# A change to a kernel

A Trainium2 kernel in raw Bass. Each change is traced through the code before it is run; then its result is given, and at the end why.

## The inputs

From the reference program:

~~~python
kernel_name = 'mk_flamingo_gated_d1_seqx_r4_4e5f4d'
~~~

The reference program's inputs, by name, type and shape:

~~~text
x: float32 [8, 256, 512]
ctx_2048: float32 [8, 256, 512]
mask_BxS2_bk0: bool [8, 256]
g_xattn: float32 [1]
g_ffn: float32 [1]
L0_ffn_w_router: float32 [8, 512]
L0_ffn_w_gate: float32 [8, 192, 512]
L0_ffn_w_up: float32 [8, 192, 512]
L0_ffn_w_down: float32 [8, 512, 192]
~~~

## The kernel

This version passes the check below. Parts that the changes do not touch are left out, as marked.

~~~python
import concourse.bass as bass
from concourse import mybir
from concourse.alu_op_type import AluOpType as ALU
from contextlib import ExitStack
B, S, D = 8, 256, 512
T = B * S
E, I = 8, 192
NTK = 16
NT = 39
NTP = 40
KC = 4
DW = 520
ROWS = T + 128
NWG = 24
NU = NWG + 2 * E
NST = 3
EPS = 1e-5
SCALE = float(D) ** -0.5
def flamingo(nc, x, ctxn, ctxt, mask, gates, wr, wgu, wd1, wd2, cst, cstb, out):
    fp32 = mybir.dt.float32
    f32r = mybir.dt.float32r
    bf16 = mybir.dt.bfloat16
    i32 = mybir.dt.int32
    u32 = mybir.dt.uint32
    ACT = mybir.ActivationFunctionType
    AX = mybir.AxisListType
    x2s = nc.dram_tensor("x2s", [ROWS, DW], fp32, kind="Internal").ap()
    ctx = ExitStack()
    with ctx:
        def sb(name, shape, dt=fp32, where=None):
            return (where or ctx).enter_context(nc.sbuf_tensor(name, shape, dt))
        def pb(name):
            return ctx.enter_context(nc.psum_tensor(name, [128, 512], fp32))
        def sem(name):
            return ctx.enter_context(nc.semaphore(name))
# ... lines 36 to 42 left out
        CS = sb("CS", [128, 446])
        ident = CS[:, 0:128]
        io128 = CS[:, 128:256]
        tv = CS[:, 256:272]
        io8 = CS[:, 272:304].rearrange("p (i k e) -> p i k e", i=2, k=2)
# ... lines 48 to 51 left out
        rcol = CS[:, 338:339]
# ... lines 53 to 56 left out
        CB = sb("CB", [128, 264], bf16)
        tri = CB[:, 0:128]
        onesb = CB[:, 128:256]
        idb = CB[0:B, 256:264]
        WR = sb("WR", [128, KC, E])
        MV = sb("MV", [128, 4, 16])
        rs1 = sb("rs1", [128, 16])
        rs2 = sb("rs2", [128, 16])
        mv1 = sb("mv1", [128, 16, 2])
        mv2 = sb("mv2", [128, 16, 2])
        st = sb("st", [128, 2, 6])
        nmx = sb("nmx", [128, 16])
        rsum = sb("rsum", [128, 16])
        rinv = sb("rinv", [128, 16])
        GB = sb("GB", [128, 10])
        comb = sb("comb", [128, 16, E])
        Rn = sb("Rn", [128, 9, 2, E], bf16)
        MS = sb("MS", [128, 8, 2, E], bf16)
        IXI = sb("IXI", [128, NTP], i32)
        EJ = sb("EJ", [128, NTP, E])
        ER = sb("ER", [1, NTP], i32)
        a = ExitStack()
        X = sb("X", [128, 3, 2, D], where=a)
        CT = sb("CT", [128, 2, KC, S], where=a)
        CX = sb("CX", [128, 2, 2, D], where=a)
        XL = sb("XL", [128, D], where=a)
        XLT = sb("XLT", [128, 2, KC, 128], where=a)
        P = sb("P", [128, 2, S], where=a)
        PT = sb("PT", [128, 2, 2, 128], where=a)
        Y2 = sb("Y2", [128, 2, D], where=a)
        Y2T = sb("Y2T", [128, KC, 128], where=a)
        WS = sb("WS", [128, NST, 512], where=a)
        TA = sb("TA", [128, 4, 128], f32r, where=a)
        TB = sb("TB", [128, 4, 128], f32r, where=a)
        Z = Y2[:].rearrange("p i d -> p (i d)")[:, 0:DW]
# ... lines 92 to 98 left out
        L = sb("L", [128, 2, E], where=a)
        mx = sb("mx", [128, 2, 8], where=a)
        ix = sb("ix", [128, 2, 8], u32, where=a)
        ixf = sb("ixf", [128, 2, 2], where=a)
        dd = sb("dd", [128, 2, 1], where=a)
        e2 = sb("e2", [128, 2, 1], where=a)
        den = sb("den", [128, 2, 1], where=a)
        cc = sb("cc", [128, 2, 2], where=a)
        OH = sb("OH", [128, 2, 2, E], where=a)
        pbs = sb("pbs", [128, 2, E], where=a)
        pr = sb("pr", [128, 2, 2, E], where=a)
        sl = sb("sl", [128, 2, 2], where=a)
        Qi = sb("Qi", [128, 2, 2], i32, where=a)
        Qf = sb("Qf", [128, 2, 2], where=a)
        rr = sb("rr", [128, 2, 2], where=a)
# ... lines 114 to 120 left out
        selE = sb("selE", [128, NTP, E], bf16, where=a)
        eq8 = lte[:, 1, :]
        Tsb = sb("Tsb", [128, 128], where=a)
        zz = sb("zz", [128, NTP], where=a)
        a.close()
        b_ = ExitStack()
        NX = 3
        XG = sb("XG", [128, NX, DW], where=b_)
        XTh = sb("XTh", [128, 2, KC, 128], f32r, where=b_)
        XTl = sb("XTl", [128, 2, KC, 128], f32r, where=b_)
        SG = sb("SG", [128, 2, I], where=b_)
        H = sb("H", [128, 2, 256], where=b_)
        HTh = sb("HTh", [128, 2, 2, 128], f32r, where=b_)
        HTl = sb("HTl", [128, 2, 2, 128], f32r, where=b_)
        YT = sb("YT", [128, 3, D], where=b_)
        cj8 = sb("cj8", [128, 2, E], where=b_)
        cj = sb("cj", [128, 4], where=b_)
        b_.close()
        A0, A1, S0, S1, PO, PL, PC, PTB = [pb(n) for n in ("A0", "A1", "S0", "S1", "PO", "PL", "PC", "PTB")]
        SC = [S0, S1]
# ... lines 141 to 145 left out
        s_ws = [sem(f"s_ws{i}") for i in range(NST)]
        s_z = sem("s_z")
        s_zd = sem("s_zd")
        s_d = sem("s_d")
# ... lines 150 to 154 left out
        s_st1 = sem("s_st1")
        s_rs1 = sem("s_rs1")
        s_xl = sem("s_xl")
        s_t1 = sem("s_t1")
        s_xt = sem("s_xt")
        s_sc = sem("s_sc")
        s_mx = sem("s_mx")
# ... lines 162 to 166 left out
        s_st2 = sem("s_st2")
        s_rs2 = sem("s_rs2")
        s_y2 = sem("s_y2")
        s_t2 = sem("s_t2")
# ... lines 171 to 182 left out
        s_wl = sem("s_wl")
        s_so = sem("s_so")
        s_sy = [sem(f"s_sy{i}") for i in range(2)]
# ... lines 186 to 190 left out
        s_ixi = sem("s_ixi")
# ... lines 192 to 209 left out
        block = ctx.enter_context(nc.Block())
        def wunit(u):
            if u < NWG:
                return wgu[u], WGhf[:, 512 * u:512 * u + 512]
            e, second = (u - NWG) // 2, (u - NWG) % 2
            if second:
                return wd2[e], WD2[:, e, :]
            return wd1[e], WD1h[:, e, :]
        def units(s):
            return range(min(NU, 5 * s // 2), min(NU, 5 * (s + 1) // 2))
        STEPS = NTK + 6
        @block.sync
        def _(sp):
            sp.dma_start(CS[:, :], cst).then_inc(s_c, 16)
            sp.dma_start(X[:, 0, :, :], x[0]).then_inc(s_x[0], 16)
            sp.dma_start(mrow[:], mask).then_inc(s_m, 16)
            sp.dma_start(gr[:, :], gates).then_inc(s_m, 16)
            def loadx(b):
                if b >= 3:
                    sp.wait_ge(s_so, 16 * (b - 2))
                sp.dma_start(X[:, b % 3, :, :], x[b]).then_inc(s_x[b % 3], 16)
            def load(b):
                if b >= 2:
                    sp.wait_ge(s_sc, 2 * (b - 1))
                sp.dma_start(CT[:, b % 2, :, :], ctxt[b]).then_inc(s_ct[b % 2], 16)
                if b >= 2:
                    sp.wait_ge(s_pv, 2 * (b - 1))
                sp.dma_start(CX[:, b % 2, :, :], ctxn[b]).then_inc(s_cx[b % 2], 16)
            load(0)
            sp.dma_start(CB[:, :], cstb).then_inc(s_c, 16)
            sp.dma_start(WR[:, :, :], wr).then_inc(s_c, 16)
            loadx(1)
            load(1)
            loadx(2)
            sp.wait_ge(s_z, 1)
            sp.dma_start(x2s[T:ROWS, :], Z).then_inc(s_zd, 16)
            sp.dma_start(out[T:ROWS, :], Z[:, 0:D]).then_inc(s_zd, 16)
            for s in range(STEPS + 2):
                for u in units(s):
                    if u >= NST:
                        sp.wait_ge(s_wl, u - NST + 1)
                    sp.dma_start(WS[:, u % NST, :], wunit(u)[0]).then_inc(s_ws[u % NST], 16)
                t = s - 2
                if 0 <= t < NTK and t % 2 == 1:
                    b = t // 2
                    sp.wait_ge(s_x2, t + 1)
                    sp.dma_start(out[b * S:(b + 1) * S, :].rearrange("(p i) d -> p i d", i=2),
                                 X[:, b % 3, :, :]).then_inc(s_so, 16)
                t = s - 3
                if 0 <= t < NTK:
                    b, i = t // 2, t % 2
                    sp.wait_ge(s_y2, t + 1)
                    sp.dma_start(x2s[b * S:(b + 1) * S, 0:D].rearrange("(p i) d -> p i d", i=2)[:, i, :],
                                 Y2[:, t % 2, :]).then_inc(s_sy[t % 2], 16)
                    if i == 1 and b + 3 < B:
                        loadx(b + 3)
                if s >= 3 and (s - 3) % 2 == 0 and (s - 3) // 2 + 2 < B:
                    load((s - 3) // 2 + 2)
                if s >= 8 and s % 2 == 0 and (s - 8) // 2 < B:
                    b = (s - 8) // 2
                    sp.wait_ge(s_cb, b + 1)
                    sp.dma_start(x2s[b * S:(b + 1) * S, D:DW].rearrange("(p i) d -> p i d", i=2),
                                 comb[:, 2 * b:2 * b + 2, :]).then_inc(s_scb, 16)
        @block.gpsimd
        def _(pool):
# ... lines 275 to 277 left out
            def settle():
                if last[0]:
                    pool.wait_ge(*last[0])
            def rstd(mv, k, rs, s_in, s_out):
                last[0] = (s_out, k + 1)
                pool.wait_ge(s_in, k + 1)
                pool.tensor_tensor(out=rs[:, k:k + 1], in0=mv[:, k, 1:2], in1=mhalf, op=ALU.pow).then_inc(s_out, 1)
            def lo(u):
                pool.wait_ge(s_wh, u + 1)
                hi = wunit(u)[1]
                p = slice(0, 128)
                if u < NWG:
                    dst = WGlf[:, 512 * u:512 * u + 512]
                elif (u - NWG) % 2 == 0:
                    dst = WD1l[:, (u - NWG) // 2, :]
                else:
                    p = slice(64, 128)
                    dst = hi
                    settle()
                pool.tensor_tensor(out=dst[p], in0=WS[p, u % NST, :], in1=hi[p].bitcast(fp32),
                                   op=ALU.subtract).then_inc(s_wl, 1)
                last[0] = (s_wl, u + 1)
                if p.start:
                    settle()
            rstd(mv1, 0, rs1, s_st1, s_rs1)
            for s in range(STEPS):
                us = list(units(s))
                if s + 1 < NTK:
                    rstd(mv1, s + 1, rs1, s_st1, s_rs1)
                if us:
                    lo(us[0])
                if 0 <= s - 2 < NTK:
                    rstd(mv2, s - 2, rs2, s_st2, s_rs2)
                for u in us[1:]:
                    lo(u)
            pool.wait_ge(s_ixi, 1)
            pool.wait_ge(s_zd, 32)
            pool.wait_ge(s_sy[0], 16 * 8)
            pool.wait_ge(s_sy[1], 16 * 8)
            pool.wait_ge(s_scb, 16 * 8)
            pool.wait_ge(s_so, 16 * 8)
            def gather(j):
                if j >= NX:
                    pool.wait_ge(s_tx, j - NX + 1)
                    pool.wait_ge(s_cj, j - NX + 1)
                pool.indirect_dma_start(out=XG[:, j % NX, :], out_offset=None, in_=x2s,
                                        in_offset=bass.IndirectOffsetOnAxis(ap=IXI[:, j:j + 1], axis=0))\
                    .then_inc(s_g[j % NX], 16)
            for j in range(NX):
                gather(j)
            for j in range(NT):
# ... lines 329 to 334 left out
                if j + NX < NT:
                    gather(j + NX)
            pool.wait_ge(s_add, 16 * NT)
        @block.scalar
        def _(act):
            act.wait_ge(s_m, 32)
            act.activation(gt[:, :], gr[:, :], ACT.Tanh).then_inc(s_gt, 1)
            def ev1(k):
                act.wait_ge(s_t1, k + 1)
                if k >= 2:
                    act.wait_ge(s_sc, k - 1)
                act.activation(XLT[:, k % 2, :, :], A0[:, :].rearrange("p (k c) -> p k c", k=KC), ACT.Copy)\
                    .then_inc(s_xt, 1)
            def exp(k):
                act.wait_ge(s_mx, k + 1)
                if k >= 2:
                    act.wait_ge(s_tp, k - 1)
                act.activation(P[:, k % 2, :], SC[k % 2][:, 0:S], ACT.Exp, bias=nmx[:, k:k + 1], scale=SCALE,
                               accum_out=rsum[:, k:k + 1]).then_inc(s_ex, 1)
            def evp(k):
                act.wait_ge(s_tp, k + 1)
                if k >= 2:
                    act.wait_ge(s_pv, k - 1)
                act.activation(PT[:, k % 2, :, :], SC[k % 2][:, 256:512].rearrange("p (k c) -> p k c", k=2),
                               ACT.Copy).then_inc(s_pt, 1)
            def ev2(k):
                act.wait_ge(s_t2, k + 1)
                if k >= 1:
                    act.wait_ge(s_rt, k)
                act.activation(Y2T[:, :, :], A1[:, :].rearrange("p (k c) -> p k c", k=KC), ACT.Copy)\
                    .then_inc(s_y2t, 1)
            def hi(u):
                act.wait_ge(s_ws[u % NST], 16 * (u // NST + 1))
                act.activation(wunit(u)[1], WS[:, u % NST, :], ACT.Copy).then_inc(s_wh, 1)
            for s in range(STEPS):
                us = list(units(s))
                if 0 <= s - 2 < NTK:
                    evp(s - 2)
                if s < NTK:
                    ev1(s)
                if us:
                    hi(us[0])
                if 0 <= s - 1 < NTK:
                    exp(s - 1)
                for u in us[1:]:
                    hi(u)
                if 0 <= s - 3 < NTK:
                    ev2(s - 3)
                if s >= 6 and s % 2 == 0 and (s - 6) // 2 < B:
                    b = (s - 6) // 2
                    act.wait_ge(s_dd, b + 1)
                    if b:
                        act.wait_ge(s_cb, b)
                    act.activation(e2[:, :, :], dd[:, :, :], ACT.Exp).then_inc(s_e2, 1)
            act.wait_ge(s_ejp, 1)
            act.activation(EJ[:, :, :], PL[:, 0:NTP * E].rearrange("p (j e) -> p j e", e=E), ACT.Copy)\
                .then_inc(s_ej, 1)
            def xhi(j):
                act.wait_ge(s_tx, j + 1)
                if j >= 2:
                    act.wait_ge(s_gu, j - 1)
                act.activation(XTh[:, j % 2, :, :], (A0, A1)[j % 2][:, :].rearrange("p (k c) -> p k c", k=KC),
                               ACT.Copy).then_inc(s_xh, 1)
            def silu(j):
                act.wait_ge(s_gu, j + 1)
                if j >= 2:
                    act.wait_ge(s_h, j - 1)
                act.activation(SG[:, j % 2, :], SC[j % 2][:, 0:I], ACT.Silu).then_inc(s_sg, 1)
            def hhi(j):
                act.wait_ge(s_th, j + 1)
                if j >= 2:
                    act.wait_ge(s_dn, j - 1)
                act.activation(HTh[:, j % 2, :, :], (PC, PTB)[j % 2][:, 0:256].rearrange("p (k c) -> p k c", k=2),
                               ACT.Copy).then_inc(s_hh, 1)
            def yev(j):
                act.wait_ge(s_dn, j + 1)
                act.wait_ge(s_cj, j + 1)
                if j >= 3:
                    act.wait_ge(s_add, 16 * (j - 2))
                act.activation(YT[:, j % 3, :], (PO, PL)[j % 2][:, :], ACT.Copy, scale=cj[:, j % 4:j % 4 + 1])\
                    .then_inc(s_y, 1)
            xhi(0)
            for j in range(NT + 1):
                if j + 1 < NT:
                    xhi(j + 1)
                if j < NT:
                    silu(j)
                if j >= 1:
                    yev(j - 1)
                if j < NT:
                    hhi(j)
        @block.vector
        def _(dve):
            chain = [0]
            def link(ins):
                chain[0] += 1
                ins.then_inc(s_d, 1)
                dve.wait_ge(s_d, chain[0])
            link(dve.memset(Rn[:, 0, 0, :], 0.0))
            link(dve.memset(gv[:, :], 0.0))
            dve.wait_ge(s_c, 48)
            dve.wait_ge(s_m, 32)
            def stats(src, mv, k, s_out):
                link(dve.bn_stats(st[:, k % 2, :], src))
                link(dve.bn_aggr(mv[:, k, :], st[:, k % 2, :]))
                dve.tensor_scalar(mv[:, k, 1:2], mv[:, k, 1:2], EPS, None, ALU.add).then_inc(s_out, 1)
            def st1(k):
                if k % 2 == 0:
                    dve.wait_ge(s_x[(k // 2) % 3], 16 * (k // 6 + 1))
                stats(X[:, (k // 2) % 3, k % 2, :], mv1, k, s_st1)
            def xln(k):
                dve.wait_ge(s_rs1, k + 1)
                if k:
                    dve.wait_ge(s_t1, k)
                dve.tensor_scalar(XL[:, :], X[:, (k // 2) % 3, k % 2, :], mv1[:, k, 0:1], rs1[:, k:k + 1],
                                  ALU.subtract, ALU.mult).then_inc(s_xl, 1)
            def rowmax(k):
                dve.wait_ge(s_sc, k + 1)
                link(dve.reduce_max(nmx[:, k:k + 1], SC[k % 2][:, 0:S], AX.X))
                dve.tensor_scalar(nmx[:, k:k + 1], nmx[:, k:k + 1], -SCALE, None, ALU.mult).then_inc(s_mx, 1)
            def x2(k):
                dve.wait_ge(s_ex, k + 1)
                link(dve.reciprocal(rinv[:, k:k + 1], rsum[:, k:k + 1]))
                link(dve.tensor_tensor(rinv[:, k:k + 1], rinv[:, k:k + 1], GB[:, k // 2:k // 2 + 1], ALU.mult))
                dve.wait_ge(s_pv, k + 1)
                xt = X[:, (k // 2) % 3, k % 2, :]
                dve.scalar_tensor_tensor(out=xt, in0=PO[:, :], scalar=rinv[:, k:k + 1], in1=xt,
                                         op0=ALU.mult, op1=ALU.add).then_inc(s_x2, 1)
                dve.wait_ge(s_x2, k + 1)
                stats(xt, mv2, k, s_st2)
            def x2ln(k):
                dve.wait_ge(s_rs2, k + 1)
                if k == 0:
                    dve.wait_ge(s_zd, 32)
                if k >= 2:
                    dve.wait_ge(s_t2, k - 1)
                    dve.wait_ge(s_sy[k % 2], 16 * (k // 2))
                dve.tensor_scalar(Y2[:, k % 2, :], X[:, (k // 2) % 3, k % 2, :], mv2[:, k, 0:1], rs2[:, k:k + 1],
                                  ALU.subtract, ALU.mult).then_inc(s_y2, 1)
            def route1(b):
                dve.wait_ge(s_rt, 2 * b + 2)
                dve.tensor_copy(L[:, :, :], PL[:, 0:16].rearrange("p (i e) -> p i e", i=2)).then_inc(s_lc, 1)
                dve.wait_ge(s_lc, b + 1)
                for i in range(2):
                    link(dve.max(out=mx[:, i, :], in_=L[:, i, :]))
                for i in range(2):
                    link(dve.max_index(out=ix[:, i, :], in_max=mx[:, i, :], in_values=L[:, i, :]))
                if b:
                    dve.wait_ge(s_e2, b)
                dve.tensor_tensor(dd[:, :, :], mx[:, :, 1:2], mx[:, :, 0:1], ALU.subtract).then_inc(s_dd, 1)
                link(dve.tensor_copy(ixf[:, :, :], ix[:, :, 0:2]))
                link(dve.tensor_tensor(OH[:, :, :, :], io8, ixf[:, :, :].unsqueeze(3).to_broadcast([128, 2, 2, E]),
                                       ALU.is_equal))
                link(dve.tensor_tensor(MS[:, b, :, :], OH[:, :, 0, :], OH[:, :, 1, :], ALU.add))
                if b:
                    link(dve.tensor_tensor(Rn[:, b, 0, :], Rn[:, b - 1, 1, :], MS[:, b - 1, 1, :], ALU.add))
                dve.tensor_tensor(Rn[:, b, 1, :], Rn[:, b, 0, :], MS[:, b, 0, :], ALU.add).then_inc(s_ms, 1)
                dve.wait_ge(s_ms, b + 1)
                if b == B - 1:
                    dve.tensor_tensor(Rn[:, B, 0, :], Rn[:, b, 1, :], MS[:, b, 1, :], ALU.add).then_inc(s_ms, 1)
            def route2(b):
                dve.wait_ge(s_cum, b + 1)
                dve.tensor_tensor(pbs[:, :, :], PC[:, 0:16].rearrange("p (i e) -> p i e", i=2), eb16, ALU.add)\
                    .then_inc(s_cr, 1)
                dve.wait_ge(s_cr, b + 1)
                link(dve.tensor_tensor(pr[:, :, :, :], OH[:, :, :, :],
                                       pbs[:, :, :].unsqueeze(2).to_broadcast([128, 2, 2, E]), ALU.mult))
                link(dve.reduce_sum(sl[:, :, :], pr[:, :, :, :], AX.X))
                link(dve.tensor_scalar(Qi[:, :, :], sl[:, :, :], 1.0 / 128, -0.49609375, ALU.mult, ALU.add))
                link(dve.tensor_copy(Qf[:, :, :], Qi[:, :, :]))
                link(dve.scalar_tensor_tensor(out=rr[:, :, :], in0=Qf[:, :, :], scalar=-128.0, in1=sl[:, :, :],
                                              op0=ALU.mult, op1=ALU.add))
                if b:
                    dve.wait_ge(s_tab, b)
                for i in range(2):
                    for k in range(2):
                        n = 2 * i + k
                        dve.tensor_scalar(TA[:, n, :], io128, Qf[:, i, k:k + 1], None, ALU.is_equal)
                        last = dve.tensor_scalar(TB[:, n, :], io128, rr[:, i, k:k + 1],
                                                 tv[:, 2 * b + i:2 * b + i + 1], ALU.is_equal, ALU.mult)
                last.then_inc(s_oh, 1)
                dve.wait_ge(s_e2, b + 1)
                link(dve.tensor_scalar(den[:, :, :], e2[:, :, :], 1.0, None, ALU.add))
                link(dve.reciprocal(cc[:, :, 0:1], den[:, :, :]))
                link(dve.tensor_tensor(cc[:, :, 1:2], cc[:, :, 0:1], e2[:, :, :], ALU.mult))
                link(dve.tensor_scalar(cc[:, :, :], cc[:, :, :], GB[:, 8:9], None, ALU.mult))
                link(dve.tensor_tensor(pr[:, :, :, :], OH[:, :, :, :],
                                       cc[:, :, :].unsqueeze(3).to_broadcast([128, 2, 2, E]), ALU.mult))
                dve.tensor_tensor(comb[:, 2 * b:2 * b + 2, :], pr[:, :, 0, :], pr[:, :, 1, :], ALU.add)\
                    .then_inc(s_cb, 1)
                dve.wait_ge(s_cb, b + 1)
            st1(0)
            link(dve.tensor_scalar(mbf, mrow[:, :], 1e30, -1e30, ALU.mult, ALU.add))
            link(dve.tensor_reduce(va[:, :], mrow[:, :], AX.X, ALU.max))
            dve.tensor_scalar(mb[:, :], mbf, va[:, 0:1], None, ALU.mult).then_inc(s_mb, 1)
            dve.wait_ge(s_gt, 1)
            link(dve.tensor_scalar(gv[:, 0:8], ident[0:B, 0:B], va[:, 0:1], gt[:, 0:1], ALU.mult, ALU.mult))
            dve.tensor_scalar(gv[:, 8:9], ident[0:B, 0:1], gt[:, 1:2], None, ALU.mult).then_inc(s_gv, 1)
            xln(0)
            dve.wait_ge(s_gb, 1)
            dve.tensor_copy(GB[:, :], PC[:, 0:10]).then_inc(s_gbc, 1)
            dve.wait_ge(s_gbc, 1)
            for s in range(STEPS):
                if 0 <= s - 3 < NTK:
                    x2ln(s - 3)
                if s + 1 < NTK:
                    st1(s + 1)
                if 0 <= s - 1 < NTK:
                    rowmax(s - 1)
                if s + 1 < NTK:
                    xln(s + 1)
                if s >= 6 and s % 2 == 0 and (s - 6) // 2 < B:
                    route1((s - 6) // 2)
                if s >= 7 and s % 2 == 1 and (s - 7) // 2 < B:
                    route2((s - 7) // 2)
                if 0 <= s - 2 < NTK:
                    x2(s - 2)
            dve.wait_ge(s_cnt, 1)
            link(dve.tensor_scalar(nti[:, :], PC[:, 0:8], 1.0 / 128, 0.49609375, ALU.mult, ALU.add))
            link(dve.tensor_copy(ntf[:, :], nti[:, :]))
# ... lines 555 to 562 left out
            dve.tensor_tensor(selE[:, :, :], sel[:, :].unsqueeze(2).to_broadcast([128, NTP, E]),
                              eq8.unsqueeze(1).to_broadcast([128, NTP, E]), ALU.mult).then_inc(s_sel, 1)
            dve.wait_ge(s_ixp, 1)
            link(dve.tensor_scalar(zz[:, :], PC[:, 0:NTP], 0.0, rcol, ALU.is_equal, ALU.mult))
            dve.scalar_tensor_tensor(out=IXI[:, :], in0=PC[:, 0:NTP], scalar=float(T), in1=zz[:, :],
                                     op0=ALU.add, op1=ALU.add).then_inc(s_ixi, 1)
            dve.wait_ge(s_erp, 1)
            dve.tensor_copy(ER[:, :], PO[0:1, 0:NTP]).then_inc(s_er, 1)
            dve.wait_ge(s_ej, 1)
            def xlo(j):
                dve.wait_ge(s_xh, j + 1)
                dve.tensor_tensor(XTl[:, j % 2, :, :], (A0, A1)[j % 2][:, :].rearrange("p (k c) -> p k c", k=KC),
                                  XTh[:, j % 2, :, :].bitcast(fp32), ALU.subtract).then_inc(s_xlo, 1)
            def mul(j):
                dve.wait_ge(s_sg, j + 1)
                if j >= 2:
                    dve.wait_ge(s_th, j - 1)
                dve.tensor_tensor(H[:, j % 2, 0:I], SG[:, j % 2, :], SC[j % 2][:, I:2 * I], ALU.mult)
                dve.tensor_tensor(H[:, j % 2, I:256], SG[:, j % 2, 128:I], SC[j % 2][:, I + 128:2 * I], ALU.mult)\
                    .then_inc(s_h, 1)
            def hlo(j):
                dve.wait_ge(s_hh, j + 1)
                dve.tensor_tensor(HTl[:, j % 2, :, :],
                                  (PC, PTB)[j % 2][:, 0:256].rearrange("p (k c) -> p k c", k=2),
                                  HTh[:, j % 2, :, :].bitcast(fp32), ALU.subtract).then_inc(s_hl, 1)
            def coef(j):
                if j >= 4:
                    dve.wait_ge(s_y, j - 3)
                link(dve.tensor_tensor(cj8[:, j % 2, :], XG[:, j % NX, D:DW], EJ[:, j, :], ALU.mult))
                dve.reduce_sum(cj[:, j % 4:j % 4 + 1], cj8[:, j % 2, :], AX.X).then_inc(s_cj, 1)
            xlo(0)
            for j in range(NT):
                if j + 1 < NT:
                    xlo(j + 1)
                dve.wait_ge(s_g[j % NX], 16 * (j // NX + 1))
                coef(j)
                mul(j)
                hlo(j)
        @block.tensor
        def _(pe):
# ... lines 603 to 605 left out
            def t1(k):
                pe.wait_ge(s_xl, k + 1)
                if k:
                    pe.wait_ge(s_xt, k)
                for c in range(KC):
                    m = pe.transpose(A0[:, 128 * c:128 * c + 128], XL[:, 128 * c:128 * c + 128], ident)
                m.then_inc(s_t1, 1)
            def tp(k):
                pe.wait_ge(s_ex, k + 1)
                for c in range(2):
                    m = pe.transpose(SC[k % 2][:, 256 + 128 * c:384 + 128 * c],
                                     P[:, k % 2, 128 * c:128 * c + 128], ident)
                m.then_inc(s_tp, 1)
# ... lines 619 to 638 left out
            def t2(k):
                pe.wait_ge(s_y2, k + 1)
                if k:
                    pe.wait_ge(s_y2t, k)
                for c in range(KC):
                    m = pe.transpose(A1[:, 128 * c:128 * c + 128], Y2[:, k % 2, 128 * c:128 * c + 128], ident)
                m.then_inc(s_t2, 1)
            def rt(k):
                pe.wait_ge(s_y2t, k + 1)
                b, i = k // 2, k % 2
                if i == 0 and b:
                    pe.wait_ge(s_lc, b)
                for c in range(KC):
                    m = pe.matmul(PL[:, 8 * i:8 * i + 8], Y2T[:, c, :], WR[:, c, :], start=(c == 0), stop=(c == KC - 1))
                m.then_inc(s_rt, 1)
            def cum(b):
                pe.wait_ge(s_ms, b + 1)
                if b:
                    pe.wait_ge(s_cr, b)
                o = PC[:, 0:16]
                pe.matmul(o, tri, MS[:, b, :, :].rearrange("p i e -> p (i e)"), start=True, stop=False)
                pe.matmul(o, onesb, Rn[:, b, :, :].rearrange("p i e -> p (i e)"), start=False, stop=True)\
                    .then_inc(s_cum, 1)
            def tab(b):
                pe.wait_ge(s_oh, b + 1)
                for n in range(4):
                    m = pe.matmul(PTB[:, 0:128], TA[:, n, :], TB[:, n, :], start=(b == 0 and n == 0),
                                  stop=(b == B - 1 and n == 3))
                m.then_inc(s_tab, 1)
# ... lines 668 to 697 left out
            pe.wait_ge(s_er, 1)
            pe.wait_ge(s_wl, NU)
            pe.wait_ge(s_ixi, 1)
            def tx(j):
                pe.wait_ge(s_g[j % NX], 16 * (j // NX + 1))
                if j >= 2:
                    pe.wait_ge(s_xlo, j - 1)
                for c in range(KC):
                    m = pe.transpose((A0, A1)[j % 2][:, 128 * c:128 * c + 128],
                                     XG[:, j % NX, 128 * c:128 * c + 128], ident)
                m.then_inc(s_tx, 1)
            def gu(j, e):
                if j >= 2:
                    pe.wait_ge(s_h, j - 1)
                o = SC[j % 2][:, 0:2 * I]
                pe.wait_ge(s_xh, j + 1)
                for c in range(KC):
                    pe.matmul(o, XTh[:, j % 2, c, :], WGh[:, bass.ds(e, 1), c, :], start=(c == 0), stop=False)
                    pe.matmul(o, XTh[:, j % 2, c, :], WGl[:, bass.ds(e, 1), c, :], start=False, stop=False)
                pe.wait_ge(s_xlo, j + 1)
                for c in range(KC):
                    m = pe.matmul(o, XTl[:, j % 2, c, :], WGh[:, bass.ds(e, 1), c, :], start=False, stop=(c == KC - 1))
                m.then_inc(s_gu, 1)
            def th(j):
                pe.wait_ge(s_h, j + 1)
                if j >= 2:
                    pe.wait_ge(s_hl, j - 1)
                o = (PC, PTB)[j % 2]
                for c in range(2):
                    m = pe.transpose(o[:, 128 * c:128 * c + 128], H[:, j % 2, 128 * c:128 * c + 128], ident)
                m.then_inc(s_th, 1)
            def down(j, e):
                o = (PO, PL)[j % 2][:, :]
                if j >= 2:
                    pe.wait_ge(s_y, j - 1)
                elif j == 1:
                    pe.wait_ge(s_ej, 1)
                pe.wait_ge(s_hh, j + 1)
                pe.matmul(o, HTh[:, j % 2, 0, :], WD1h[:, bass.ds(e, 1), :], start=True, stop=False)
                pe.matmul(o, HTh[:, j % 2, 0, :], WD1l[:, bass.ds(e, 1), :], start=False, stop=False)
                pe.matmul(o, HTh[:, j % 2, 1, :], WD2[:, bass.ds(e, 1), :], start=False, stop=False)
                pe.wait_ge(s_hl, j + 1)
                pe.matmul(o, HTl[:, j % 2, 0, :], WD1h[:, bass.ds(e, 1), :], start=False, stop=False)
                pe.matmul(o, HTl[0:64, j % 2, 1, :], WD2[0:64, bass.ds(e, 1), :], start=False, stop=True)\
                    .then_inc(s_dn, 1)
            tx(0)
            prev = None
            for j in range(NT + 1):
                if j + 1 < NT:
                    tx(j + 1)
                if j < NT:
                    e = pe.value_load(ER[0:1, j:j + 1], min_val=0, max_val=E - 1)
                    gu(j, e)
                if j >= 1:
                    down(j - 1, prev)
                if j < NT:
                    th(j)
                    prev = e
def _consts():
# ... lines 757 to 763 left out
    c[:, 272:304] = np.tile(np.arange(8), 4)[None, :]
    c[:, 304:320] = np.tile(np.arange(8) * 2048, 2)[None, :]
# ... lines 766 to 774 left out
def kernel(**inputs):
# ... lines 776 to 804 left out
    for name, v in arrays.items():
        feed[f"in_{name}"] = v
        args.append(nc.dram_tensor(f"in_{name}", v.shape, mybir.dt.from_np(v.dtype), kind="ExternalInput").ap())
    args.append(nc.dram_tensor("out_0", (ROWS, D), mybir.dt.float32, kind="ExternalOutput").ap())
# ... lines 809 to 812 left out
~~~

## The check

Each version is built for the chip and then run in the instruction-level simulator with its race detector on. The run must end, and the outputs must be finite and agree with the reference within bounds. A version can fail by a data race, a semaphore race, a deadlock, NaN or inf, wrong values, a read of memory that it has not written, or a refusal by the build. The simulator fills memory that was never written with NaN and refuses most reads of bytes that still belong to an earlier tile.

## Change 1, to the kernel above

~~~diff
--- before.py
+++ after.py
@@ -13,7 +13,7 @@
 ROWS = T + 128
 NWG = 24
 NU = NWG + 2 * E
-NST = 3
+NST = 4
 EPS = 1e-5
 SCALE = float(D) ** -0.5
 def flamingo(nc, x, ctxn, ctxt, mask, gates, wr, wgu, wd1, wd2, cst, cstb, out):
@@ -59,9 +59,10 @@
         onesb = CB[:, 128:256]
         idb = CB[0:B, 256:264]
         WR = sb("WR", [128, KC, E])
-        MV = sb("MV", [128, 4, 16])
         rs1 = sb("rs1", [128, 16])
         rs2 = sb("rs2", [128, 16])
+        nb1 = sb("nb1", [128, 16])
+        nb2 = sb("nb2", [128, 16])
         mv1 = sb("mv1", [128, 16, 2])
         mv2 = sb("mv2", [128, 16, 2])
         st = sb("st", [128, 2, 6])
@@ -73,7 +74,6 @@
         Rn = sb("Rn", [128, 9, 2, E], bf16)
         MS = sb("MS", [128, 8, 2, E], bf16)
         IXI = sb("IXI", [128, NTP], i32)
-        EJ = sb("EJ", [128, NTP, E])
         ER = sb("ER", [1, NTP], i32)
         a = ExitStack()
         X = sb("X", [128, 3, 2, D], where=a)
@@ -121,10 +121,10 @@
         selE = sb("selE", [128, NTP, E], bf16, where=a)
         eq8 = lte[:, 1, :]
         Tsb = sb("Tsb", [128, 128], where=a)
-        zz = sb("zz", [128, NTP], where=a)
+        zz = P[:, 0, 0:NTP]
         a.close()
         b_ = ExitStack()
-        NX = 3
+        NX = 6
         XG = sb("XG", [128, NX, DW], where=b_)
         XTh = sb("XTh", [128, 2, KC, 128], f32r, where=b_)
         XTl = sb("XTl", [128, 2, KC, 128], f32r, where=b_)
@@ -133,6 +133,7 @@
         HTh = sb("HTh", [128, 2, 2, 128], f32r, where=b_)
         HTl = sb("HTl", [128, 2, 2, 128], f32r, where=b_)
         YT = sb("YT", [128, 3, D], where=b_)
+        EJ = sb("EJ", [128, NTP, E], where=b_)
         cj8 = sb("cj8", [128, 2, E], where=b_)
         cj = sb("cj", [128, 4], where=b_)
         b_.close()
@@ -155,6 +156,8 @@
         s_st1 = sem("s_st1")
         s_rs1 = sem("s_rs1")
         s_xl = sem("s_xl")
+        s_nb1 = sem("s_nb1")
+        s_nb2 = sem("s_nb2")
         s_t1 = sem("s_t1")
         s_xt = sem("s_xt")
         s_sc = sem("s_sc")
@@ -216,7 +219,7 @@
                 return wd2[e], WD2[:, e, :]
             return wd1[e], WD1h[:, e, :]
         def units(s):
-            return range(min(NU, 5 * s // 2), min(NU, 5 * (s + 1) // 2))
+            return range(min(NU, max(0, 5 * s // 2)), min(NU, max(0, 5 * (s + 1) // 2)))
         STEPS = NTK + 6
         @block.sync
         def _(sp):
@@ -244,11 +247,7 @@
             sp.wait_ge(s_z, 1)
             sp.dma_start(x2s[T:ROWS, :], Z).then_inc(s_zd, 16)
             sp.dma_start(out[T:ROWS, :], Z[:, 0:D]).then_inc(s_zd, 16)
-            for s in range(STEPS + 2):
-                for u in units(s):
-                    if u >= NST:
-                        sp.wait_ge(s_wl, u - NST + 1)
-                    sp.dma_start(WS[:, u % NST, :], wunit(u)[0]).then_inc(s_ws[u % NST], 16)
+            for s in range(STEPS):
                 t = s - 2
                 if 0 <= t < NTK and t % 2 == 1:
                     b = t // 2
@@ -301,15 +300,13 @@
                     settle()
             rstd(mv1, 0, rs1, s_st1, s_rs1)
             for s in range(STEPS):
-                us = list(units(s))
+                us = list(units(s - 1))
                 if s + 1 < NTK:
                     rstd(mv1, s + 1, rs1, s_st1, s_rs1)
-                if us:
-                    lo(us[0])
+                for u in us:
+                    lo(u)
                 if 0 <= s - 2 < NTK:
                     rstd(mv2, s - 2, rs2, s_st2, s_rs2)
-                for u in us[1:]:
-                    lo(u)
             pool.wait_ge(s_ixi, 1)
             pool.wait_ge(s_zd, 32)
             pool.wait_ge(s_sy[0], 16 * 8)
@@ -363,23 +360,52 @@
                     act.wait_ge(s_rt, k)
                 act.activation(Y2T[:, :, :], A1[:, :].rearrange("p (k c) -> p k c", k=KC), ACT.Copy)\
                     .then_inc(s_y2t, 1)
+            def xln(k):
+                act.wait_ge(s_nb1, k + 1)
+                if k:
+                    act.wait_ge(s_t1, k)
+                act.activation(XL[:, :], X[:, (k // 2) % 3, k % 2, :], ACT.Identity, bias=nb1[:, k:k + 1],
+                               scale=rs1[:, k:k + 1]).then_inc(s_xl, 1)
+            def x2ln(k):
+                act.wait_ge(s_nb2, k + 1)
+                if k == 0:
+                    act.wait_ge(s_zd, 32)
+                if k >= 2:
+                    act.wait_ge(s_t2, k - 1)
+                    act.wait_ge(s_sy[k % 2], 16 * (k // 2))
+                act.activation(Y2[:, k % 2, :], X[:, (k // 2) % 3, k % 2, :], ACT.Identity, bias=nb2[:, k:k + 1],
+                               scale=rs2[:, k:k + 1]).then_inc(s_y2, 1)
+            asked = [0]
+            def load_w(upto):
+                for u in range(asked[0], min(NU, upto + 1)):
+                    asked[0] = u + 1
+                    if u >= NST:
+                        act.wait_ge(s_wl, u - NST + 1)
+                    act.dma_start(WS[:, u % NST, :], wunit(u)[0]).then_inc(s_ws[u % NST], 16)
             def hi(u):
+                load_w(u)
                 act.wait_ge(s_ws[u % NST], 16 * (u // NST + 1))
                 act.activation(wunit(u)[1], WS[:, u % NST, :], ACT.Copy).then_inc(s_wh, 1)
+            load_w(NST - 1)
+            xln(0)
             for s in range(STEPS):
                 us = list(units(s))
+                if 0 <= s - 3 < NTK:
+                    x2ln(s - 3)
                 if 0 <= s - 2 < NTK:
                     evp(s - 2)
                 if s < NTK:
                     ev1(s)
-                if us:
-                    hi(us[0])
+                if s + 1 < NTK:
+                    xln(s + 1)
                 if 0 <= s - 1 < NTK:
                     exp(s - 1)
-                for u in us[1:]:
-                    hi(u)
                 if 0 <= s - 3 < NTK:
                     ev2(s - 3)
+                for u in us:
+                    hi(u)
+                for u in units(s - 1):
+                    load_w(u + NST)
                 if s >= 6 and s % 2 == 0 and (s - 6) // 2 < B:
                     b = (s - 6) // 2
                     act.wait_ge(s_dd, b + 1)
@@ -387,6 +413,7 @@
                         act.wait_ge(s_cb, b)
                     act.activation(e2[:, :, :], dd[:, :, :], ACT.Exp).then_inc(s_e2, 1)
             act.wait_ge(s_ejp, 1)
+            act.wait_ge(s_ixi, 1)
             act.activation(EJ[:, :, :], PL[:, 0:NTP * E].rearrange("p (j e) -> p j e", e=E), ACT.Copy)\
                 .then_inc(s_ej, 1)
             def xhi(j):
@@ -415,10 +442,10 @@
                     .then_inc(s_y, 1)
             xhi(0)
             for j in range(NT + 1):
+                if j < NT:
+                    silu(j)
                 if j + 1 < NT:
                     xhi(j + 1)
-                if j < NT:
-                    silu(j)
                 if j >= 1:
                     yev(j - 1)
                 if j < NT:
@@ -434,121 +461,184 @@
             link(dve.memset(gv[:, :], 0.0))
             dve.wait_ge(s_c, 48)
             dve.wait_ge(s_m, 32)
+            def mark(ins):
+                chain[0] += 1
+                ins.then_inc(s_d, 1)
+                return chain[0]
+            def need(n):
+                dve.wait_ge(s_d, n)
             def stats(src, mv, k, s_out):
-                link(dve.bn_stats(st[:, k % 2, :], src))
-                link(dve.bn_aggr(mv[:, k, :], st[:, k % 2, :]))
+                n = mark(dve.bn_stats(st[:, k % 2, :], src))
+                yield
+                need(n)
+                n = mark(dve.bn_aggr(mv[:, k, :], st[:, k % 2, :]))
+                yield
+                need(n)
                 dve.tensor_scalar(mv[:, k, 1:2], mv[:, k, 1:2], EPS, None, ALU.add).then_inc(s_out, 1)
+                yield
             def st1(k):
                 if k % 2 == 0:
                     dve.wait_ge(s_x[(k // 2) % 3], 16 * (k // 6 + 1))
-                stats(X[:, (k // 2) % 3, k % 2, :], mv1, k, s_st1)
-            def xln(k):
-                dve.wait_ge(s_rs1, k + 1)
-                if k:
-                    dve.wait_ge(s_t1, k)
-                dve.tensor_scalar(XL[:, :], X[:, (k // 2) % 3, k % 2, :], mv1[:, k, 0:1], rs1[:, k:k + 1],
-                                  ALU.subtract, ALU.mult).then_inc(s_xl, 1)
+                yield from stats(X[:, (k // 2) % 3, k % 2, :], mv1, k, s_st1)
+            def nbias(mv, rs, nb, k, s_in, s_out):
+                dve.wait_ge(s_in, k + 1)
+                dve.tensor_scalar(nb[:, k:k + 1], mv[:, k, 0:1], rs[:, k:k + 1], -1.0, ALU.mult, ALU.mult)\
+                    .then_inc(s_out, 1)
+                yield
             def rowmax(k):
                 dve.wait_ge(s_sc, k + 1)
-                link(dve.reduce_max(nmx[:, k:k + 1], SC[k % 2][:, 0:S], AX.X))
+                n = mark(dve.reduce_max(nmx[:, k:k + 1], SC[k % 2][:, 0:S], AX.X))
+                yield
+                need(n)
                 dve.tensor_scalar(nmx[:, k:k + 1], nmx[:, k:k + 1], -SCALE, None, ALU.mult).then_inc(s_mx, 1)
+                yield
             def x2(k):
                 dve.wait_ge(s_ex, k + 1)
-                link(dve.reciprocal(rinv[:, k:k + 1], rsum[:, k:k + 1]))
-                link(dve.tensor_tensor(rinv[:, k:k + 1], rinv[:, k:k + 1], GB[:, k // 2:k // 2 + 1], ALU.mult))
+                n = mark(dve.reciprocal(rinv[:, k:k + 1], rsum[:, k:k + 1]))
+                yield
+                need(n)
+                n = mark(dve.tensor_tensor(rinv[:, k:k + 1], rinv[:, k:k + 1], GB[:, k // 2:k // 2 + 1], ALU.mult))
+                yield
+                need(n)
                 dve.wait_ge(s_pv, k + 1)
                 xt = X[:, (k // 2) % 3, k % 2, :]
                 dve.scalar_tensor_tensor(out=xt, in0=PO[:, :], scalar=rinv[:, k:k + 1], in1=xt,
                                          op0=ALU.mult, op1=ALU.add).then_inc(s_x2, 1)
+                yield
                 dve.wait_ge(s_x2, k + 1)
-                stats(xt, mv2, k, s_st2)
-            def x2ln(k):
-                dve.wait_ge(s_rs2, k + 1)
-                if k == 0:
-                    dve.wait_ge(s_zd, 32)
-                if k >= 2:
-                    dve.wait_ge(s_t2, k - 1)
-                    dve.wait_ge(s_sy[k % 2], 16 * (k // 2))
-                dve.tensor_scalar(Y2[:, k % 2, :], X[:, (k // 2) % 3, k % 2, :], mv2[:, k, 0:1], rs2[:, k:k + 1],
-                                  ALU.subtract, ALU.mult).then_inc(s_y2, 1)
+                yield from stats(xt, mv2, k, s_st2)
             def route1(b):
                 dve.wait_ge(s_rt, 2 * b + 2)
                 dve.tensor_copy(L[:, :, :], PL[:, 0:16].rearrange("p (i e) -> p i e", i=2)).then_inc(s_lc, 1)
+                yield
                 dve.wait_ge(s_lc, b + 1)
                 for i in range(2):
-                    link(dve.max(out=mx[:, i, :], in_=L[:, i, :]))
+                    n = mark(dve.max(out=mx[:, i, :], in_=L[:, i, :]))
+                    yield
+                need(n)
                 for i in range(2):
-                    link(dve.max_index(out=ix[:, i, :], in_max=mx[:, i, :], in_values=L[:, i, :]))
+                    n = mark(dve.max_index(out=ix[:, i, :], in_max=mx[:, i, :], in_values=L[:, i, :]))
+                    yield
                 if b:
                     dve.wait_ge(s_e2, b)
                 dve.tensor_tensor(dd[:, :, :], mx[:, :, 1:2], mx[:, :, 0:1], ALU.subtract).then_inc(s_dd, 1)
-                link(dve.tensor_copy(ixf[:, :, :], ix[:, :, 0:2]))
-                link(dve.tensor_tensor(OH[:, :, :, :], io8, ixf[:, :, :].unsqueeze(3).to_broadcast([128, 2, 2, E]),
-                                       ALU.is_equal))
-                link(dve.tensor_tensor(MS[:, b, :, :], OH[:, :, 0, :], OH[:, :, 1, :], ALU.add))
+                yield
+                need(n)
+                n = mark(dve.tensor_copy(ixf[:, :, :], ix[:, :, 0:2]))
+                yield
+                need(n)
+                n = mark(dve.tensor_tensor(OH[:, :, :, :], io8,
+                                           ixf[:, :, :].unsqueeze(3).to_broadcast([128, 2, 2, E]), ALU.is_equal))
+                yield
+                need(n)
+                n = mark(dve.tensor_tensor(MS[:, b, :, :], OH[:, :, 0, :], OH[:, :, 1, :], ALU.add))
+                yield
                 if b:
-                    link(dve.tensor_tensor(Rn[:, b, 0, :], Rn[:, b - 1, 1, :], MS[:, b - 1, 1, :], ALU.add))
+                    n = mark(dve.tensor_tensor(Rn[:, b, 0, :], Rn[:, b - 1, 1, :], MS[:, b - 1, 1, :], ALU.add))
+                    yield
+                need(n)
                 dve.tensor_tensor(Rn[:, b, 1, :], Rn[:, b, 0, :], MS[:, b, 0, :], ALU.add).then_inc(s_ms, 1)
+                yield
                 dve.wait_ge(s_ms, b + 1)
                 if b == B - 1:
                     dve.tensor_tensor(Rn[:, B, 0, :], Rn[:, b, 1, :], MS[:, b, 1, :], ALU.add).then_inc(s_ms, 1)
+                    yield
             def route2(b):
                 dve.wait_ge(s_cum, b + 1)
                 dve.tensor_tensor(pbs[:, :, :], PC[:, 0:16].rearrange("p (i e) -> p i e", i=2), eb16, ALU.add)\
                     .then_inc(s_cr, 1)
+                yield
                 dve.wait_ge(s_cr, b + 1)
-                link(dve.tensor_tensor(pr[:, :, :, :], OH[:, :, :, :],
-                                       pbs[:, :, :].unsqueeze(2).to_broadcast([128, 2, 2, E]), ALU.mult))
-                link(dve.reduce_sum(sl[:, :, :], pr[:, :, :, :], AX.X))
-                link(dve.tensor_scalar(Qi[:, :, :], sl[:, :, :], 1.0 / 128, -0.49609375, ALU.mult, ALU.add))
-                link(dve.tensor_copy(Qf[:, :, :], Qi[:, :, :]))
-                link(dve.scalar_tensor_tensor(out=rr[:, :, :], in0=Qf[:, :, :], scalar=-128.0, in1=sl[:, :, :],
-                                              op0=ALU.mult, op1=ALU.add))
+                n = mark(dve.tensor_tensor(pr[:, :, :, :], OH[:, :, :, :],
+                                           pbs[:, :, :].unsqueeze(2).to_broadcast([128, 2, 2, E]), ALU.mult))
+                yield
+                need(n)
+                n = mark(dve.reduce_sum(sl[:, :, :], pr[:, :, :, :], AX.X))
+                yield
+                need(n)
+                n = mark(dve.tensor_scalar(Qi[:, :, :], sl[:, :, :], 1.0 / 128, -0.49609375, ALU.mult, ALU.add))
+                yield
+                need(n)
+                n = mark(dve.tensor_copy(Qf[:, :, :], Qi[:, :, :]))
+                yield
+                need(n)
+                n = mark(dve.scalar_tensor_tensor(out=rr[:, :, :], in0=Qf[:, :, :], scalar=-128.0, in1=sl[:, :, :],
+                                                  op0=ALU.mult, op1=ALU.add))
+                yield
                 if b:
                     dve.wait_ge(s_tab, b)
                 for i in range(2):
                     for k in range(2):
-                        n = 2 * i + k
-                        dve.tensor_scalar(TA[:, n, :], io128, Qf[:, i, k:k + 1], None, ALU.is_equal)
-                        last = dve.tensor_scalar(TB[:, n, :], io128, rr[:, i, k:k + 1],
+                        dve.tensor_scalar(TA[:, 2 * i + k, :], io128, Qf[:, i, k:k + 1], None, ALU.is_equal)
+                        yield
+                need(n)
+                for i in range(2):
+                    for k in range(2):
+                        last = dve.tensor_scalar(TB[:, 2 * i + k, :], io128, rr[:, i, k:k + 1],
                                                  tv[:, 2 * b + i:2 * b + i + 1], ALU.is_equal, ALU.mult)
+                        if 2 * i + k < 3:
+                            yield
                 last.then_inc(s_oh, 1)
+                yield
                 dve.wait_ge(s_e2, b + 1)
-                link(dve.tensor_scalar(den[:, :, :], e2[:, :, :], 1.0, None, ALU.add))
-                link(dve.reciprocal(cc[:, :, 0:1], den[:, :, :]))
-                link(dve.tensor_tensor(cc[:, :, 1:2], cc[:, :, 0:1], e2[:, :, :], ALU.mult))
-                link(dve.tensor_scalar(cc[:, :, :], cc[:, :, :], GB[:, 8:9], None, ALU.mult))
-                link(dve.tensor_tensor(pr[:, :, :, :], OH[:, :, :, :],
-                                       cc[:, :, :].unsqueeze(3).to_broadcast([128, 2, 2, E]), ALU.mult))
+                n = mark(dve.tensor_scalar(den[:, :, :], e2[:, :, :], 1.0, None, ALU.add))
+                yield
+                need(n)
+                n = mark(dve.reciprocal(cc[:, :, 0:1], den[:, :, :]))
+                yield
+                need(n)
+                n = mark(dve.tensor_tensor(cc[:, :, 1:2], cc[:, :, 0:1], e2[:, :, :], ALU.mult))
+                yield
+                need(n)
+                n = mark(dve.tensor_scalar(cc[:, :, :], cc[:, :, :], GB[:, 8:9], None, ALU.mult))
+                yield
+                need(n)
+                n = mark(dve.tensor_tensor(pr[:, :, :, :], OH[:, :, :, :],
+                                           cc[:, :, :].unsqueeze(3).to_broadcast([128, 2, 2, E]), ALU.mult))
+                yield
+                need(n)
                 dve.tensor_tensor(comb[:, 2 * b:2 * b + 2, :], pr[:, :, 0, :], pr[:, :, 1, :], ALU.add)\
                     .then_inc(s_cb, 1)
+                yield
                 dve.wait_ge(s_cb, b + 1)
-            st1(0)
+            def queue(*parts):
+                for p in parts:
+                    yield from p
+            def weave(main, side):
+                for _ in main:
+                    next(side, None)
+                for _ in side:
+                    pass
+            for _ in st1(0):
+                pass
             link(dve.tensor_scalar(mbf, mrow[:, :], 1e30, -1e30, ALU.mult, ALU.add))
             link(dve.tensor_reduce(va[:, :], mrow[:, :], AX.X, ALU.max))
             dve.tensor_scalar(mb[:, :], mbf, va[:, 0:1], None, ALU.mult).then_inc(s_mb, 1)
             dve.wait_ge(s_gt, 1)
             link(dve.tensor_scalar(gv[:, 0:8], ident[0:B, 0:B], va[:, 0:1], gt[:, 0:1], ALU.mult, ALU.mult))
             dve.tensor_scalar(gv[:, 8:9], ident[0:B, 0:1], gt[:, 1:2], None, ALU.mult).then_inc(s_gv, 1)
-            xln(0)
+            for _ in nbias(mv1, rs1, nb1, 0, s_rs1, s_nb1):
+                pass
             dve.wait_ge(s_gb, 1)
             dve.tensor_copy(GB[:, :], PC[:, 0:10]).then_inc(s_gbc, 1)
             dve.wait_ge(s_gbc, 1)
             for s in range(STEPS):
+                main, side = [], []
                 if 0 <= s - 3 < NTK:
-                    x2ln(s - 3)
+                    main.append(nbias(mv2, rs2, nb2, s - 3, s_rs2, s_nb2))
                 if s + 1 < NTK:
-                    st1(s + 1)
+                    main.append(st1(s + 1))
                 if 0 <= s - 1 < NTK:
-                    rowmax(s - 1)
+                    main.append(rowmax(s - 1))
                 if s + 1 < NTK:
-                    xln(s + 1)
+                    main.append(nbias(mv1, rs1, nb1, s + 1, s_rs1, s_nb1))
+                if 0 <= s - 2 < NTK:
+                    main.append(x2(s - 2))
                 if s >= 6 and s % 2 == 0 and (s - 6) // 2 < B:
-                    route1((s - 6) // 2)
+                    side.append(route1((s - 6) // 2))
                 if s >= 7 and s % 2 == 1 and (s - 7) // 2 < B:
-                    route2((s - 7) // 2)
-                if 0 <= s - 2 < NTK:
-                    x2(s - 2)
+                    side.append(route2((s - 7) // 2))
+                weave(queue(*main), queue(*side))
             dve.wait_ge(s_cnt, 1)
             link(dve.tensor_scalar(nti[:, :], PC[:, 0:8], 1.0 / 128, 0.49609375, ALU.mult, ALU.add))
             link(dve.tensor_copy(ntf[:, :], nti[:, :]))
@@ -563,8 +653,8 @@
             dve.tensor_tensor(selE[:, :, :], sel[:, :].unsqueeze(2).to_broadcast([128, NTP, E]),
                               eq8.unsqueeze(1).to_broadcast([128, NTP, E]), ALU.mult).then_inc(s_sel, 1)
             dve.wait_ge(s_ixp, 1)
-            link(dve.tensor_scalar(zz[:, :], PC[:, 0:NTP], 0.0, rcol, ALU.is_equal, ALU.mult))
-            dve.scalar_tensor_tensor(out=IXI[:, :], in0=PC[:, 0:NTP], scalar=float(T), in1=zz[:, :],
+            link(dve.tensor_scalar(zz, PC[:, 0:NTP], 0.0, rcol, ALU.is_equal, ALU.mult))
+            dve.scalar_tensor_tensor(out=IXI[:, :], in0=PC[:, 0:NTP], scalar=float(T), in1=zz,
                                      op0=ALU.add, op1=ALU.add).then_inc(s_ixi, 1)
             dve.wait_ge(s_erp, 1)
             dve.tensor_copy(ER[:, :], PO[0:1, 0:NTP]).then_inc(s_er, 1)
@@ -592,11 +682,11 @@
                 dve.reduce_sum(cj[:, j % 4:j % 4 + 1], cj8[:, j % 2, :], AX.X).then_inc(s_cj, 1)
             xlo(0)
             for j in range(NT):
+                mul(j)
                 if j + 1 < NT:
                     xlo(j + 1)
                 dve.wait_ge(s_g[j % NX], 16 * (j // NX + 1))
                 coef(j)
-                mul(j)
                 hlo(j)
         @block.tensor
         def _(pe):
@@ -743,11 +833,11 @@
             tx(0)
             prev = None
             for j in range(NT + 1):
-                if j + 1 < NT:
-                    tx(j + 1)
                 if j < NT:
                     e = pe.value_load(ER[0:1, j:j + 1], min_val=0, max_val=E - 1)
                     gu(j, e)
+                if j + 1 < NT:
+                    tx(j + 1)
                 if j >= 1:
                     down(j - 1, prev)
                 if j < NT:
~~~

### Trace

1. Hunks in order.
 - `NST` 3 to 4 (WS slots, `s_ws` semaphores).
 - `MV` dropped; `nb1`, `nb2` added; `EJ` leaves the permanent area.
 - `zz` becomes `P[:, 0, 0:NTP]`; `NX` 3 to 6 (XG slots, `s_g`); `EJ` is placed after `YT` in overlay b_.
 - `s_nb1`, `s_nb2` added; `units` clamped at 0.
 - SP loop: WS loads removed, range `STEPS + 2` becomes `STEPS`.
 - Pool: `lo` lags one step (`units(s - 1)`).
 - ACT: gains `xln`, `x2ln`, `load_w`; `hi` moves later; `EJ` copy waits `s_ixi`; `silu` goes before `xhi`.
 - DVE: linked calls become generators with `mark`/`need`, woven; `nbias` added; `mul` goes first.
 - PE: `tx(j + 1)` after `gu(j)`.

2. Overlay bytes per partition, from the start of area a. X 0..12288, CT ..20480, CX ..28672, XL ..30720, XLT ..34816, P ..36864. Area b: XG 6*2080 = 12480, XTh ..16576, XTl ..20672, SG ..22208, H ..24256, HTh ..26304, HTl ..28352, YT ..34496, EJ 1280 bytes ..35776. EJ covers the end of XLT and the start of P[0], so it covers `zz`. Can the EJ write overtake the `zz` read? ACT has `act.wait_ge(s_ixi, 1)`, and `s_ixi` is raised by the instruction that reads `zz`. Closed.

3. XG slots 3..5 reach all of X and 192 bytes of CT. The gathers wait `s_ixi`, `s_sy`, `s_so`, `s_scb`. ACT's read of X in `x2ln` precedes `s_y2`, and the Y2 DMA behind it precedes `s_sy`. The CT reads on PE precede the late routing matmuls. The gather waits order these overwrites.

4. `nb1`: DVE waits `s_rs1`, writes `nb1[k]`, raises `s_nb1`. ACT waits `s_nb1 >= k + 1` and reads nb1, rs1 and X. rs1 is ordered through DVE's wait on Pool. The value is rs*x - mean*rs, equal to the former form. The operands are [128, 1] pointer bias and scale, which the Trainium skill gives for ACTIVATE (ScalarE: Activation LUTs). `nb2` is alike; `x2ln` carries `s_zd`, `s_t2` and `s_sy` over to ACT.

5. Weight ring. `load_w(3)` fills units 0..3. At s=1 `hi(4)` calls `load_w(4)`, which waits `s_wl >= 1`. Pool step 1 does `rstd(mv1, 2)` (needs `s_st1 >= 3`, from DVE step 1 before its rowmax) and then `lo(0)`. At s=3 `hi(9)` waits `s_wl >= 6`, that is `lo(5)`, in Pool step 3 after `rstd(mv1, 4)`. Pool step 2 ends on `s_st2 >= 1`, from `x2(0)` in DVE step 2, which needs `evp(0)` in ACT step 2. No cycle. The last units: `units(15)` is 37..39, and Pool reaches them at s=16. `s_wl` reaches 40.

6. Does weaving lose a DVE dependency? In route1, both `max` calls come before `need(n)`; `ixf`, `OH` and `MS` each follow a `need`; `Rn[b, 1]` follows a `need` for the later of MS and `Rn[b, 0]`. In route2, `TA` reads Qf after the `need` placed before `rr`; `TB` comes after `need(n)` for `rr`; `last.then_inc(s_oh, 1)` attaches to TB's fourth write. The second `weave` loop drains the side, including the wait on `s_cb`. `s_d` is raised only by this in-order queue, so count n stands for the n-th marked instruction.

7. route2's wait on `s_cum` now comes before rowmax in the same step. Whether PE's `cum` is queued ahead of something that needs that rowmax lies in the left-out PE loop, so nothing is rested on it.

8. SP loop, run by hand. `STEPS = NTK + 6` = 22, so `range(STEPS)` gives s = 0..21.
 - Output stores: t = s-2, odd, up to 15, so s = 17. Eight stores, `s_so` = 128.
 - Y2 stores: t = s-3 up to 15, so s = 18. `s_sy[0]` = `s_sy[1]` = 128.
 - `load` up to b=7: (s-3)//2+2 = 7 at s = 13. Inside.
 - comb stores: `if s >= 8 and s % 2 == 0 and (s - 8) // 2 < B`. s = 8 gives b=0, s = 14 gives b=3, s = 20 gives b=6. b=7 needs s = 22.
 The earlier range of 24 contained s = 22; the new one stops at 21. Only seven comb stores are issued.

9. Is the eighth store issued elsewhere? The statement after this block is `@block.gpsimd`, and the diff adds no other DMA out of `comb`. The only visible increment of `s_scb` is `.then_inc(s_scb, 16)` in that branch, so it ends at 7*16 = 112.

10. Who waits? Pool, before the gathers: `pool.wait_ge(s_scb, 16 * 8)`, that is 128. It stays there for ever. No gather is issued and no `s_g` rises. PE stops in `tx(0)` on `s_g[0] >= 16`. ACT stops in `xhi(0)` on `s_tx`, DVE in `xlo(0)` on `s_xh`. A full increment of 16 per DMA is the count in the Trainium skill (DMA: Bandwidth & Descriptors), so seven DMAs cannot supply 128.

11. The remaining reorderings. At j, PE does `gu(j)` before `tx(j+1)`; ACT `silu(j)` before `xhi(j+1)`; DVE `mul(j)` before `xlo(j+1)`. `gu(0)` needs `xh` 1 and `xlo` 1, both issued before the loops. `tx(j+1)` waits `s_xlo >= j`, already issued. Consistent, though never reached.

12. Weighing. Dataflow, overlays and the weight ring close on printed lines, except for what lies in the left-out PE lines. The shortened SP range drops the store of `comb` for b=7 on every schedule, and Pool's wait for 128 against 112 cannot be met. The forecast is a hang before the expert phase, with the gathers and all later engines stopped behind it.

Verdict before the run: it deadlocks (chance of passing: 3 in 100).

### Result

The version deadlocked.

~~~text
DeadlockException: Deadlock detected!
simulate(): machine quiescent with 31 timeline(s) still parked — deadlock:
  core 0 I-1191: parked on SemWait { wait: SyncWait { sync_type: semaphore, id: 171, ant_name: Some("s_tx"), wait_mode: sem_ge_imm, wait_value: Some(1), wait_reg: None }, receive_overhead_ns: 8 }
  core 0 I-2596: parked on SemWait { wait: SyncWait { sync_type: semaphore, id: 172, ant_name: Some("s_xh"), wait_mode: sem_ge_imm, wait_value: Some(1), wait_reg: None }, receive_overhead_ns: 7 }
[cut]
~~~

## Trying a fix

Steps 8 to 10 of the trace found it: `s_scb` ends at 112 against Pool's 128. Message I-1191, parked on `s_tx` 1, is the ACT wait of `xhi(0)`; I-2596, `s_xh` 1, is the DVE wait of `xlo(0)`. Pool's line is cut. SP has to reach s = 22.

~~~diff
--- before.py
+++ after.py
@@ -248,5 +248,5 @@
             sp.dma_start(x2s[T:ROWS, :], Z).then_inc(s_zd, 16)
             sp.dma_start(out[T:ROWS, :], Z[:, 0:D]).then_inc(s_zd, 16)
-            for s in range(STEPS):
+            for s in range(STEPS + 1):
                 t = s - 2
                 if 0 <= t < NTK and t % 2 == 1:
~~~

At s = 22 SP issues only the `comb` store for b = 7, after `s_cb >= 8`, which `route2(7)` raises at DVE step 21; `s_scb` reaches 128. No space is added. The parked waits show ACT and DVE had finished their earlier phases. What remains is the expert phase, never run: six XG slots, EJ over P, and the new orders. By its waits none conflicts, though left-out scatter lines and the numeric bounds keep some risk. Chance of passing: 90 in 100.

The patched version passed the check.

The run confirms that trip 22 was all that was missing; the patched version was not run on a chip. The patch cures the fault: the eighth store is issued and Pool's wait stands. It adds no order beyond that store and gives up nothing of the change. The other branches of the SP loop end by s = 18, so none needs mending. The expert phase passed only as a whole, so no hunk there is proven alone. The try is wrong to list "EJ over P" as never run: the copy into `EJ` stands before `xhi(0)` on ACT, and DVE waits `s_ej` before `xlo(0)`, so that copy had been done when the two parked. Only the reads of `EJ` in `coef` had not run.

## Why change 1 failed

The rule comes from the code: SP stores `comb` for batch b at s = 2b + 8, and the wait on `s_scb` before the gathers counts all B of them. The old range of STEPS + 2 trips protected this, as its last s was 23. A chip would hang too (not run): the Trainium skill (Debugging Trainium Hangs) lists unsatisfiable semaphore waits as a cause.

The trace in hindsight. The forecast of the trace was right and its cause is the real one; steps 8 to 10 decided it and hold.

Step 3 is false in "XG slots 3..5 reach all of X": those slots span bytes 6240 to 12480, so they cover X only from 6240 to 12288, plus 192 bytes of CT.

Step 7 left open, on left-out PE lines, whether the earlier wait on `s_cum` could block. The patched version keeps that order and passes, so the simulator does not deadlock there. The pass likewise clears the weight ring, the overlay of `EJ` on `zz` and the reordered expert loops in the simulator only.

To carry over. When a change shortens the range of a loop, recompute the last trip of every branch that remains, and compare each semaphore's total with the final wait on it.
